# A change to a kernel

A Trainium2 kernel in raw Bass. Each change is traced through the code before it is run; then its result is given, and at the end why.

## The inputs

From the reference program:

~~~python
kernel_name = 'mk_decoder_preln_d2_seqx_r8_4ebad8'
~~~

The reference program's inputs, by name, type and shape:

~~~text
x: float32 [2, 512, 128]
ctx_1024: float32 [2, 154, 128]
mask_BxS_bf1: bool [2, 512]
mask_1x1xSxS2_bk1: bool [1, 1, 512, 154]
L0_attn_wq: float32 [128, 128]
L0_attn_bq: float32 [128]
L0_attn_wk: float32 [128, 128]
L0_attn_bk: float32 [128]
L0_attn_wv: float32 [128, 128]
L0_attn_bv: float32 [128]
L0_attn_wo: float32 [128, 128]
L0_attn_bo: float32 [128]
L0_xattn_sWq: float32 [4, 128, 512]
L0_xattn_sWk: float32 [4, 128, 512]
L0_xattn_sWv: float32 [4, 128, 512]
L0_xattn_sWo: float32 [4, 512, 128]
L0_xattn_sbo: float32 [4, 128]
L0_xattn_sg: float32 [4, 128]
L0_xattn_cWq: float32 [4, 128, 512]
L0_xattn_cWk: float32 [4, 128, 512]
L0_xattn_cWv: float32 [4, 128, 512]
L0_xattn_cWo: float32 [4, 512, 128]
L0_xattn_cbo: float32 [4, 128]
L0_xattn_cg: float32 [4, 128]
L0_xattn_fW1: float32 [4, 128, 512]
L0_xattn_fb1: float32 [4, 512]
L0_xattn_fW2: float32 [4, 512, 128]
L0_xattn_fb2: float32 [4, 128]
L0_xattn_fg: float32 [4, 128]
L0_xattn_g_out: float32 [128]
L0_ffn_Wr: float32 [128, 8]
L0_ffn_br: float32 [8]
L0_ffn_W1: float32 [8, 128, 512]
L0_ffn_b1: float32 [8, 512]
L0_ffn_W2: float32 [8, 512, 128]
L0_ffn_b2: float32 [8, 128]
L1_attn_W_q: float32 [128, 128]
L1_attn_b_q: float32 [128]
L1_attn_W_k: float32 [128, 128]
L1_attn_b_k: float32 [128]
L1_attn_W_v: float32 [128, 128]
L1_attn_b_v: float32 [128]
L1_attn_W_a: float32 [128, 128]
L1_attn_b_a: float32 [128]
L1_xattn_Wq: float32 [128, 128]
L1_xattn_bq: float32 [128]
L1_xattn_Wk: float32 [128, 128]
L1_xattn_bk: float32 [128]
L1_xattn_Wv: float32 [128, 128]
L1_xattn_bv: float32 [128]
L1_xattn_Wo: float32 [128, 128]
L1_xattn_bo: float32 [128]
L1_ffn_gate_w: float32 [8, 128]
L1_ffn_w_up: float32 [8, 384, 128]
L1_ffn_w_down: float32 [8, 128, 192]
L1_ffn_sg_gate: float32 [192, 128]
L1_ffn_sg_up: float32 [192, 128]
L1_ffn_sg_down: float32 [128, 192]
~~~

## The kernel

This version passes the check below. Parts that the changes do not touch are left out, as marked.

~~~python
import concourse.bass as bass
from concourse import mybir
from contextlib import ExitStack
F32 = mybir.dt.float32
BF16 = mybir.dt.bfloat16
F32R = mybir.dt.float32r
U8 = mybir.dt.uint8
ALU = mybir.AluOpType
ACT = mybir.ActivationFunctionType
AX = mybir.AxisListType
P = 128
B, S, D = 2, 512, 128
NT = B * S
TB = S // P
TILES = B * TB
# ... lines 16 to 18 left out
LAYERS, HEADS, DH = 4, 8, 64
PAIRS = HEADS // 2
INNER = HEADS * DH
FF, FCH = 512, 512 // P
# ... lines 23 to 28 left out
SCALE = DH ** -0.5
# ... lines 30 to 32 left out
LAYER = dict(
    var_ready=6, rstd_ready=6, normed=6, hT_full=6, hT_ready=6, y_free=6,
# ... lines 35 to 39 left out
    out_full=6, y_ready=6, up_full=8, up_ready=8,
    w_self=80, w_sout=16, w_cross=80, w_cout=16, w_ff1=16, w_ff2=16, w_small=32, dve_step=72,
# ... lines 42 to 58 left out
class Seen:
    def __init__(self):
        self.n, self.turn, self.per = {}, None, {}
    def at(self, sem, n):
        per = self.per.get(sem.name, 0) if self.turn is not None else 0
        return n + self.turn * per if per else n
    def now(self, sem):
        return self.at(sem, self.n[sem.name])
    def expect(self, sem, k=1):
        self.n[sem.name] = self.n.get(sem.name, 0) + k
        return self.n[sem.name]
    def next(self, sem, k=1):
        return self.at(sem, self.expect(sem, k))
# ... lines 72 to 80 left out
def decoder(nc, a, out):
    ctx = ExitStack()
    with ctx:
# ... lines 84 to 90 left out
        nx = sb("nx", [P, TILES, D])
# ... lines 92 to 111 left out
        rec = nx[:, TB:TILES, :].rearrange("p t d -> p (t d)")
# ... lines 113 to 122 left out
        cv = sb("cv", [P, INNER]); co = sb("co", [P, PAIRS, D])
        f1 = sb("f1", [P, FF]); f2 = sb("f2", [P, FCH, D])
        lcol = sb("lcol", [P, 3 + FCH])
# ... lines 126 to 183 left out
        gdn.append(co[0:HP, 0:2, :])
        GS = probs[0:HP, 0, :, :].rearrange("p (b c) n -> p b c n", b=B)
        GA = probs[0:HP, 1, :, :].rearrange("p (b c) n -> p b c n", b=B)
        class q:
            const = sem("const")
# ... lines 189 to 207 left out
            normed = sem("normed")
            hT_full = sem("hT_full")
            hT_ready = sem("hT_ready")
# ... lines 211 to 245 left out
            y_ready = sem("y_ready")
            up_full = sem("up_full")
            up_ready = sem("up_ready")
# ... lines 249 to 301 left out
            dve_step = sem("dve_step")
# ... lines 303 to 311 left out
        def _(sp):
# ... lines 313 to 329 left out
            def load_small(l):
                sp.dma_start(lcol[:, :], a["lcol"][l]).then_inc(q.w_small, 16)
# ... lines 332 to 340 left out
            def load_cout(l):
                sp.dma_start(co[:, :, :], a["cWo"][l].rearrange("(c p) n -> p c n", p=P)).then_inc(q.w_cout, 16)
# ... lines 343 to 367 left out
            with sp.Fori(0, LAYERS - 1) as l:
                see.enter(l, LAYER)
# ... lines 370 to 373 left out
                wait_alone(q.y_ready, see.at(q.y_ready, B))
# ... lines 375 to 379 left out
                wait_alone(q.y_ready, see.at(q.y_ready, 2 * B))
                load_cout(l + 1)
                wait_alone(q.up_ready, see.at(q.up_ready, B * FCH))
                wait_alone(q.y_free, see.at(q.y_free, 3 * B))
                load_small(l + 1)
                wait_alone(q.y_ready, see.at(q.y_ready, 3 * B))
                load_ff(l + 1)
                see.leave(LAYERS - 1)
            see.enter(LAYERS - 1, LAYER)
# ... lines 389 to 391 left out
            sp.wait_ge(q.y_ready, LAYERS * LAYER["y_ready"])
# ... lines 393 to 441 left out
        def _(pool):
            see = Seen()
            g = nc.gpsimd
            g.memset(ident[:, :], 0.0)
            g.memset(triu[:, :], 1.0)
            g.memset(ones64[:, :], 1.0)
            g.memset(neghalf[:, :], -0.5)
            g.memset(ones[:, :], 1.0).then_inc(q.pool_step, 1)
            pool.wait_ge(q.pool_step, see.next(q.pool_step))
            g.affine_select(out=ident[:, :], in_=ident[:, :], compare_op=ALU.not_equal, fill=1.0, base=0,
                            pattern=[[-1, P]], channel_multiplier=1).then_inc(q.pool_step, 1)
            g.affine_select(out=once64[:, :], in_=ones64[:, :], compare_op=ALU.is_ge, fill=0.0, base=-(P - C2),
                            pattern=[[0, DH]], channel_multiplier=1).then_inc(q.const, 1)
            g.affine_select(out=triu[:, :], in_=triu[:, :], compare_op=ALU.is_ge, fill=0.0, base=0,
                            pattern=[[1, P]], channel_multiplier=-1).then_inc(q.const, 1)
            pool.wait_ge(q.pool_step, see.next(q.pool_step))
            g.tensor_copy(identb[:, :], ident[:, :]).then_inc(q.const, 1)
            def power():
                pool.wait_ge(q.var_ready, see.next(q.var_ready))
                b = (see.n["var_ready"] - 1) % B
                g.tensor_tensor(rstd[:, b * TB:(b + 1) * TB], var[:, b * TB:(b + 1) * TB],
                                neghalf[:, 0:TB], ALU.pow).then_inc(q.rstd_ready, 1)
            def add_bias(k, b):
                pool.wait_ge(q.normed, see.next(q.normed))
                if b == 0:
                    pool.wait_ge(q.w_small, see.now(q.w_small))
                v = y[:, b * TB:(b + 1) * TB, :]
                g.tensor_tensor(v, v, lrow[:, k:k + 1, :].broadcast_to([P, TB, D]), ALU.add).then_inc(q.y_free, 1)
            def rope_sum(w):
                pool.wait_ge(q.roped, see.next(q.roped))
                r = rot[:, (see.n["roped"] - 1) % 2]
                g.tensor_tensor(r[:, 0, 0:w], r[:, 0, 0:w], r[:, 1, 0:w], ALU.add).then_inc(q.rope_ready, 1)
            def sum_tile(u, k):
                to = acc[:, u % 2, :, :]
                pool.wait_ge(q.probs_ready, see.at(q.probs_ready, 2 * (u * TB + k + 1)))
                if k == 1 and u >= 2:
                    pool.wait_ge(q.den_full, see.at(q.den_full, u - 1))
                if k > 1:
                    pool.wait_ge(q.summed, see.now(q.summed))
# ... lines 481 to 500 stand in the diff
                    for k in range(1, TB):
                        sum_tile(u, k)
                power()
                for k in range(1, TB):
                    sum_tile(5, k)
                add_bias(1, 0)
                for k in range(1, TB):
                    rope_sum(B * C)
                    sum_tile(6, k)
                rope_sum(B * C)
                for _ in range(2):
                    rope_sum(S)
                power()
                rope_sum(S)
# ... lines 515 to 523 stand in the diff
            g.memset(QA[:, :], 0.0).then_inc(q.kst_one, 1)
            pool.wait_ge(q.kst_one, 1)
            g.memset(Kst[DH:P, :, :], 0.0).then_inc(q.kst_one, 1)
            pool.wait_ge(q.kst_one, 2)
            g.memset(Kst[0:DH, :, :], 1.0).then_inc(q.kst_one, 1)
            norm_powers()
        @block.vector
        def _(dve):
            see = Seen()
            v = nc.vector
            def link(ins):
                ins.then_inc(q.dve_step, 1)
                dve.wait_ge(q.dve_step, see.next(q.dve_step))
            def alone():
                if see.turn is not None:
                    dve.sem_inc(q.dve_passed, 1)
            def norm_stats(b, src, rms):
                ts = range(b * TB, (b + 1) * TB)
                w = slice(b * TB, (b + 1) * TB)
                for t in ts:
                    ins = v.bn_stats(stats[:, t, :], src[:, t, :])
                link(ins)
                alone()
                for t in ts:
                    ins = v.bn_aggr(mv[:, t, :], stats[:, t, :])
                link(ins)
                if rms:
                    link(v.tensor_tensor(var[:, w], mv[:, w, 0], mv[:, w, 0], ALU.mult))
                    link(v.tensor_tensor(var[:, w], var[:, w], mv[:, w, 1], ALU.add))
                    v.tensor_scalar(var[:, w], var[:, w], 1.0e-16, None, ALU.max).then_inc(q.var_ready, 1)
                else:
                    v.tensor_scalar(var[:, w], mv[:, w, 1], 1.0e-5, None, ALU.add).then_inc(q.var_ready, 1)
            def norm_scale(b, src, dst, rms, last=q.normed):
                dve.wait_ge(q.rstd_ready, see.next(q.rstd_ready))
                for t in range(b * TB, (b + 1) * TB):
                    if rms:
                        ins = v.tensor_scalar(dst[:, t, :], src[:, t, :], rstd[:, t:t + 1], None, ALU.mult)
                    else:
                        ins = v.tensor_scalar(dst[:, t, :], src[:, t, :], mv[:, t, 0:1], rstd[:, t:t + 1],
                                              ALU.subtract, ALU.mult)
                ins.then_inc(last, 1)
            def norm(src, dst, rms=False, last=q.normed):
                for b in range(B):
                    norm_stats(b, src, rms)
                for b in range(B):
                    norm_scale(b, src, dst, rms, last)
# ... lines 570 to 574 left out
            def linear_attention():
                for b in range(B):
                    w = slice(b * S, (b + 1) * S)
                    for k in range(2):
# ... lines 579 to 581 left out
                        v.tensor_scalar(elu[:, k, 1, :], src[:, :], col, 0.0, ALU.add, ALU.max).then_inc(q.dve_step, 1)
                        see.expect(q.dve_step)
# ... lines 584 to 602 left out
            def rope(w, batches, first=None):
                see.expect(q.proj_full)
                dve.wait_ge(q.proj_full, see.now(q.proj_full))
                n = see.n["proj_full"] - 1
                if first is None:
# ... lines 608 to 626 left out
            def maximum_self(u, i):
# ... lines 628 to 633 left out
                see.expect(q.max_done)
            def maximum_cross(u, i):
# ... lines 636 to 640 left out
                see.expect(q.max_done)
            def shifts(first, heads, done, ready, clamp=None):
                dve.wait_ge(done, see.now(done))
                to, m = shift[:, :, 0:heads], mx[:, :, first:first + heads]
                if clamp is None:
# ... lines 646 to 653 left out
            def normalise(u, tiles):
                b, j = u // PAIRS, u % PAIRS
                see.expect(q.weighed, tiles)
                if direct(b, j, tiles):
                    dve.wait_ge(q.weighed, see.now(q.weighed))
                else:
                    dve.wait_ge(q.den_full, see.next(q.den_full))
                i = 4 + 2 * (j % 2)
                n = see.expect(q.heads_ready) - 1
                if n:
                    dve.wait_ge(q.heads_ready, see.at(q.heads_ready, n))
                link(v.reciprocal(rec, bank[i + 1][:, :]))
                v.tensor_tensor(AT[:, j, b * S:(b + 1) * S], bank[i][:, :], rec, ALU.mult).then_inc(q.heads_ready, 1)
            def residual(b):
                dve.wait_ge(q.out_full, see.next(q.out_full))
                dve.wait_ge(q.y_free, see.next(q.y_free))
                w = y[:, b * TB:(b + 1) * TB, :]
                v.tensor_tensor(w, bank[6 + b][:, :].rearrange("p (t d) -> p t d", d=D), w, ALU.add).then_inc(q.y_ready, 1)
                see.expect(q.y_ready)
            def pair_shifts(u):
                shifts(u % PAIRS * 2, 2, q.max_done, q.shift_ready)
            def pair_shifts_turned(u):
                shifts_turned(4, u % 2, q.shiftT_full, q.shiftT_ready, bank[0])
            def begin_cross(u, k):
                def keys(j):
                    rope(B * C, True, 0)
                def keys_low(j):
                    lows(KHLc, j, slice(0, B * C))
                if (u, k) == (4, TB - 1):
                    dve.wait_ge(q.y_ready, see.now(q.y_ready))
                    norm_stats(0, y, True)
                elif (u, k) == (5, 2):
                    norm_scale(0, y, nx, True)
                elif (u, k) == (6, 0):
                    keys(0)
                elif (u, k) == (6, 1):
                    keys(1)
                elif (u, k) == (6, 2):
                    keys_low(0)
                    keys(2)
                elif (u, k) == (6, 3):
                    keys_low(1)
                elif (u, k) == (7, 0):
                    keys(3)
# ... lines 698 to 703 stand in the diff
                        if k == TURN[tiles] and u + 1 < UNITS:
                            pair_shifts_turned(u + 1)
                        if u == PAIRS and k == CONTRACT[tiles]:
                            residual(0)
                        if tiles == 2 and k == 0 and u:
                            normalise(u - 1, tiles)
                        if u + 2 < UNITS:
                            for i in quota(tiles, k):
# ... lines 712 to 724 stand in the diff
                    if n:
                        lows(*units[n - 1])
                for h in range(HEADS):
                    if h == 6:
                        pair_shifts_turned(0)
                    for i in (2 * h, 2 * h + 1):
                        maximum_self(h // PAIRS, i % HEADS)
                    if h % PAIRS == PAIRS - 1:
                        pair_shifts(h // PAIRS)
                    rope(S, False)
                    lows(*units[2 * PAIRS + h - 1])
                lows(*units[-1])
                attend(maximum_self, TB)
                units = [(QHL, j, slice(b * S, (b + 1) * S)) for b in range(B) for j in range(PAIRS)]
                rope(S, False)
                rope(S, False)
                lows(*units[0])
                residual(1)
                dve.wait_ge(q.y_ready, see.now(q.y_ready))
                norm_stats(1, y, True)
                rope(S, False)
                lows(*units[1])
                norm_scale(1, y, nx, True)
                for n in range(PAIRS - 1, 2 * PAIRS):
                    if n == 2 * PAIRS - 1:
                        pair_shifts_turned(0)
                    if n >= PAIRS:
                        for i in range(2):
                            maximum_cross(n // 2 - 2, n % 2 * 2 + i)
                        if n % 2:
                            pair_shifts(n // 2 - 2)
                    rope(S, False)
                    lows(*units[n - 1])
                lows(*units[-1])
# ... lines 759 to 768 stand in the diff
                t4 = tri8[:, :, :].unsqueeze(1).broadcast_to([P, TILES, E, E])
                link(v.tensor_tensor(cmp1, a4, b4, ALU.is_gt))
                link(v.tensor_tensor(cmp2, a4, b4, ALU.is_equal))
                link(v.tensor_tensor(cmp2, cmp2, t4, ALU.mult))
                link(v.tensor_tensor(cmp1, cmp1, cmp2, ALU.add))
                link(v.tensor_reduce(cnt, cmp1, AX.X, ALU.add))
                link(v.tensor_tensor(cmp1, cmp1, a4, ALU.mult))
                link(v.tensor_reduce(csum, cmp1, AX.X, ALU.add))
            def softmax_of(src):
                link(v.tensor_reduce(row, src, AX.X, ALU.max))
                v.tensor_tensor(centred, src, row.unsqueeze(2).broadcast_to([P, TILES, E]),
                                ALU.subtract).then_inc(q.route_min, 1)
                dve.wait_ge(q.route_exp, see.next(q.route_exp))
            def share(t, src):
                link(v.tensor_reduce(row, src, AX.X, ALU.add))
                link(v.reciprocal(row, row))
                return v.tensor_tensor(t, src, row.unsqueeze(2).broadcast_to([P, TILES, E]), ALU.mult)
            def route0():
                dve.wait_ge(q.router_full, see.next(q.router_full))
                v.tensor_copy(logits, bank[0][:, 0:TILES * E].rearrange("p (t e) -> p t e", e=E)).then_inc(q.logits_read, 1)
                dve.wait_ge(q.logits_read, see.next(q.logits_read))
                softmax_of(logits)
                link(share(ex, ex))
                rank(ex)
                link(v.tensor_scalar(csum, csum, 0.8, None, ALU.is_lt))
                link(v.tensor_scalar(cnt, cnt, 1.5, None, ALU.is_lt))
                link(v.tensor_tensor(keep, csum, cnt, ALU.max))
                v.tensor_tensor(gate0, ex, keep, ALU.mult).then_inc(q.gate_ready, 1)
                for b in range(B):
                    dve.wait_ge(q.gateT_full, see.next(q.gateT_full))
                    v.tensor_copy(gateT[:, b * S:(b + 1) * S], bank[1 + b][0:E, :]).then_inc(q.gateT_ready, 1)
            def route1():
                dve.wait_ge(q.router_full, see.next(q.router_full))
                v.tensor_copy(logits, bank[0][:, 0:TILES * E].rearrange("p (t e) -> p t e", e=E)).then_inc(q.logits_read, 1)
                dve.wait_ge(q.logits_read, see.next(q.logits_read))
                rank(logits)
                softmax_of(logits)
                link(v.tensor_scalar(cnt, cnt, 2.5, None, ALU.is_lt))
                link(v.tensor_tensor(ex, ex, cnt, ALU.mult))
                link(share(gate1, ex))
            def gated(full, ready, gate, e):
                for b in range(B):
                    dve.wait_ge(full, see.next(full))
                    for t in range(TB):
                        w = x[:, b * TB + t, :]
                        sc = 1.0 if gate is None else gate[:, b * TB + t, bass.ds(e, 1)]
# ... lines 815 to 817 left out
                    see.expect(ready)
                    dve.wait_ge(ready, see.now(ready))
# ... lines 820 to 852 left out
            def split(dst, src, bias, scale, n):
                f = SPL[:, 0:n]
                link(v.tensor_scalar(f, src, bias, scale, ALU.add, ALU.mult))
# ... lines 856 to 859 left out
            def last_attention():
# ... lines 861 to 876 left out
                def maximum(i):
# ... lines 878 to 882 left out
                    see.expect(q.xm_done)
# ... lines 884 to 893 left out
                def xresidual(b):
# ... lines 895 to 897 left out
                    see.expect(q.x_ready)
# ... lines 899 to 901 left out
                shifts_turned(2 * H1, 0, q.xshT_full, q.xshT_ready, bank[0])
                for b in range(B):
                    for u in range(H1 // 2):
                        if b and u == 0:
                            divide(H1 // 4 - 1)
                        if b and u == 2:
                            xresidual(0)
                        if u >= 3 and u % 2:
                            divide((u - 3) // 2)
                        if b == 0 and u < len(XQUOTA):
                            for i in range(sum(XQUOTA[:u]), sum(XQUOTA[:u + 1])):
                                maximum(i)
                            if u == len(XQUOTA) - 1:
                                shifts(0, H1, q.xm_done, q.xsh_ready, GUARD)
                        if b == 0 and u == XTURN:
                            shifts_turned(2 * H1, 1, q.xshT_full, q.xshT_ready, bank[0])
                divide(H1 // 4 - 1)
                xresidual(1)
                dve.wait_ge(q.x_ready, see.now(q.x_ready))
            def glu_products():
                for b in range(B):
                    for c in range(2):
                        dve.wait_ge(q.glu_act, see.next(q.glu_act))
                        dve.wait_ge(q.glu_up_full, see.next(q.glu_up_full))
                        v.tensor_tensor(GA[:, b, c, :], GS[:, b, c, :], bank[2 * c + 1][0:HP, :],
                                        ALU.mult).then_inc(q.glu_ready, 1)
            see.expect(q.const, CONSTS)
            dve.wait_ge(q.x_in, see.next(q.x_in, 16))
            dve.wait_ge(q.const, see.now(q.const))
            norm(x, nx)
            masks()
            dve.wait_ge(q.ctx_full, see.next(q.ctx_full))
            v.tensor_copy(ctxT[:, :], bank[2][:, 0:B * C]).then_inc(q.ctx_ready, 1)
            dve.wait_ge(q.maskT_full, see.next(q.maskT_full))
            v.tensor_copy(maskT[:, :, :], bank[3][:, :].bitcast(BF16).rearrange("p (a c) -> p a c", a=2)).then_inc(q.maskT_ready, 1)
            dve.wait_ge(q.small_in, see.next(q.small_in, 144))
            dve.wait_ge(q.w_early, see.next(q.w_early, 32))
            linear_attention()
# ... lines 940 to 951 stand in the diff
                link(v.tensor_tensor(x[:, w, :], x[:, w, :], nx[:, w, :], ALU.add))
            norm(x, nx)
            route0()
            for b in range(B):
                dve.wait_ge(q.bias_full, see.next(q.bias_full))
                w = slice(b * TB, (b + 1) * TB)
                v.tensor_tensor(x[:, w, :], bank[6 + b][:, :].rearrange("p (t d) -> p t d", d=D), x[:, w, :],
                                ALU.add).then_inc(q.x_ready, 1)
                dve.wait_ge(q.x_ready, see.next(q.x_ready))
            with dve.Fori(0, E // 2) as i:
                see.enter(i, EXPERTS0)
                for k in range(2):
                    gated(q.moe_down_full, q.moe_x_ready, gate0, i * 2 + k)
                see.leave(E // 2)
            norm(x, nx)
            decayed()
            norm(x, nx)
            last_attention()
            norm(x, nx)
            route1()
            with dve.Fori(0, E // 2) as i:
                see.enter(i, EXPERTS1)
                for k in range(2):
                    glu_products()
                    gated(q.glu_down_full, q.glu_x_ready, gate1, i * 2 + k)
                see.leave(E // 2)
            glu_products()
            gated(q.glu_down_full, q.glu_x_ready, None, 0)
        @block.scalar
        def _(act):
            see = Seen()
            c = nc.scalar
            def input_of(b, i, gamma):
                act.wait_ge(q.hT_full, see.next(q.hT_full))
                c.activation(hT[:, b * S:(b + 1) * S], bank[i][:, :], ACT.Copy, scale=gamma).then_inc(q.hT_ready, 1)
            def inputs(gamma=1.0):
                for b in range(B):
                    input_of(b, 6 + b, gamma)
# ... lines 990 to 999 left out
            def begin_cross(u, k):
                s = u * TB + k - (6 * TB + 2)
                if 0 <= s < PAIRS:
                    high(KHLc, s, slice(0, B * C))
                elif s == PAIRS:
                    cross_values(0)
                elif s == PAIRS + 1:
                    cross_values(1)
            def cross_values(t):
                values(Vc[:, t, :], t % 2, once64[:, 0:1] if t % 2 else 1.0)
            def exps(tiles, masked):
                for u in range(B * PAIRS * tiles):
# ... lines 1012 to 1015 left out
                            act.wait_ge(q.summed, see.at(q.summed, (TB - 1) * pair + max(k, 1)))
                    for e in range(2):
                        act.wait_ge(q.scores_full, see.next(q.scores_full))
                        t = u // (PAIRS * tiles) * TB + u % tiles
                        bias = maskcol[:, t:t + 1] if masked else 0.0
                        c.activation(ring[:, 2 * (u % 4) + e, :], bank[2 + e][:, :], ACT.Exp,
                                     bias=bias, scale=SCALE).then_inc(q.probs_ready, 1)
                    see.expect(q.weighed)
                    if tiles == TB:
                        begin_cross(u // TB, u % TB)
            see.expect(q.const, CONSTS)
            inputs()
            for b in range(B):
                for k in range(2):
                    act.wait_ge(q.lin_min, see.next(q.lin_min))
                    c.activation(elu[:, k, 0, :], elu[:, k, 0, :], ACT.Exp).then_inc(q.lin_exp, 1)
            for b in range(B):
                act.wait_ge(q.gelu_full, see.next(q.gelu_full))
                c.activation(g0[:, b * S:(b + 1) * S], bank[6 + b][:, :], ACT.Gelu_apprx_tanh).then_inc(q.gelu_ready, 1)
            act.wait_ge(q.mask_ready, see.next(q.mask_ready))
            act.wait_ge(q.const, see.now(q.const))
            with act.Fori(0, LAYERS) as l:
                see.enter(l, LAYER)
                act.wait_ge(q.w_small, see.next(q.w_small, 32))
                inputs(lcol[:, 0:1])
                for b in range(B):
                    for n in range(2 * PAIRS):
                        high(QHL if n // PAIRS else KHL, n % PAIRS, slice(b * S, (b + 1) * S))
                        if b:
                            values(Vs[:, n, :], 6 + n % 2)
                exps(TB, True)
                for t in (2, 3):
                    cross_values(t)
                input_of(0, 0, lcol[:, 1:2])
                for j in range(PAIRS - 1):
                    high(QHL, j, slice(0, S))
                input_of(1, 1, lcol[:, 1:2])
                high(QHL, PAIRS - 1, slice(0, S))
# ... lines 1054 to 1061 stand in the diff
                                     bias=lcol[:, 3 + k:4 + k]).then_inc(q.up_ready, 1)
                see.leave(LAYERS)
            inputs()
            act.wait_ge(q.route_min, see.next(q.route_min))
            c.activation(ex, centred, ACT.Exp).then_inc(q.route_exp, 1)
            with act.Fori(0, E // 2) as i:
                see.enter(i, EXPERTS0)
                for k in range(2):
                    w = (q.w_expert0, q.w_expert1)[k]
                    act.wait_ge(w, see.next(w, 48))
                    for b in range(B):
                        for j in range(F0CH):
                            act.wait_ge(q.moe_up_full, see.next(q.moe_up_full))
                            c.activation(probs[:, b, j, :], bank[2 + j][:, :], ACT.Relu,
                                         bias=eb1[k][:, j:j + 1]).then_inc(q.moe_up_ready, 1)
                see.leave(E // 2)
            inputs()
            for b in range(B):
                w = slice(b * S, (b + 1) * S)
                act.wait_ge(q.decay_full, see.next(q.decay_full))
                c.activation(AG[:, w], bank[3][:, :], ACT.Sigmoid, bias=cols[:, 5:6]).then_inc(q.act_step, 1)
                act.wait_ge(q.act_step, see.next(q.act_step))
                c.activation(AG[:, w], AG[:, w], ACT.Copy, bias=1.0e-6).then_inc(q.act_step, 1)
                act.wait_ge(q.act_step, see.next(q.act_step))
                c.activation(LG[:, w], AG[:, w], ACT.Ln).then_inc(q.log_ready, 1)
                act.wait_ge(q.sums_ready, see.next(q.sums_ready))
                c.activation(EX[:, w], CS[:, w], ACT.Exp).then_inc(q.decay_ready, 1)
            inputs()
            def turned_copy():
                act.wait_ge(q.xo_full, see.next(q.xo_full))
                c.activation(OXT, bank[6][:, :], ACT.Copy).then_inc(q.xoT_ready, 1)
            for b in range(B):
                for u in range(H1 // 2 + 1):
                    if u < H1 // 2:
                        if b or u >= 2:
                            act.wait_ge(q.xpv_full, b * H1 // 2 + u - 1)
                        for n in range(4):
                            act.wait_ge(q.xs_full, see.next(q.xs_full))
# ... lines 1100 to 1109 left out
            inputs()
# ... lines 1111 to 1124 left out
        def _(pe):
# ... lines 1126 to 1128 left out
            def lend(banks, sem):
                n = see.expect(sem)
# ... lines 1131 to 1136 left out
            def input_of(b, i):
                pe.wait_ge(q.normed, see.next(q.normed))
                pe.wait_ge(reader[i], see.at(reader[i], read_at[i]))
                for t in range(TB):
                    ins = turn(bank[i][:, t * P:(t + 1) * P], nx[:, b * TB + t, :], ident[:, :])
                ins.then_inc(q.hT_full, 1)
                lend([i], q.hT_ready)
            def inputs():
                for b in range(B):
                    input_of(b, 6 + b)
# ... lines 1147 to 1150 left out
            def hT_wait(b):
                pe.wait_ge(q.hT_ready, see.at(q.hT_ready, see.n["hT_ready"] - (B - 1 - b)))
            def pair(w, wrot, j, rhs, n, i=None):
                if i is None:
# ... lines 1155 to 1196 left out
            def weigh(b, j, k, tiles, vals, ready):
# ... lines 1198 to 1202 left out
                first, last = k == 0, k == tiles - 1
                for ones_too in range(1 + direct(b, j, tiles)):
                    for e in range(2):
# ... lines 1206 to 1209 left out
                        ins = mm(bank[i + ones_too][DH * e:DH * e + DH, :], lhs,
                                 ring[:, 2 * ((j * tiles + k) % 4) + e, :], start=first, stop=last)
                ins.then_inc(q.weighed, 1)
                see.expect(q.weighed)
                if last and direct(b, j, tiles):
                    lend([i, i + 1], q.heads_ready)
            def sum_up(b, j):
# ... lines 1217 to 1221 left out
                see.expect(q.den_full)
# ... lines 1223 to 1228 left out
            def begin_cross(u, k):
                if (u, k) == (6, 0):
                    pe.wait_ge(q.w_cross, see.next(q.w_cross, 80))
                if (u, k) in ((6, 0), (6, 1), (6, 2), (7, 0)):
                    pair(ck, ckr, k if u == 6 else 3, ctxT[:, :], B * C, 0)
                elif u == 7:
                    cross_values(k - 1)
            def attend(maximum, tiles, kt, per_batch, step, vals, w):
                for u in range(UNITS):
                    b, j = u // PAIRS, u % PAIRS
                    pe.wait_ge(q.shiftT_ready, see.now(q.shiftT_ready))
                    swap = (q.swap0, q.swap1)[u % 2]
                    pe.wait_ge(swap, see.next(swap, 32))
                    for k in range(tiles):
# ... lines 1243 to 1247 left out
                        if u == 0 and k == 1:
                            pe.wait_ge(q.v_ready, see.now(q.v_ready))
                        if k:
                            weigh(b, j, k - 1, tiles, vals, before)
                        elif u:
                            weigh((u - 1) // PAIRS, (u - 1) % PAIRS, tiles - 1, tiles, vals, before)
                        if u == PAIRS and k == CONTRACT[tiles]:
                            pe.wait_ge(q.heads_ready, see.now(q.heads_ready))
# ... lines 1256 to 1259 left out
                        if tiles == TB:
                            begin_cross(u, k)
# ... lines 1262 to 1264 left out
            def contract_heads(w):
                pe.wait_ge(q.heads_ready, see.now(q.heads_ready))
                contract(1, lambda c, t: AT[:, c, t * P:(t + 1) * P], w, PAIRS)
            def contract(b, lhs, w, chunks):
# ... lines 1269 to 1274 left out
                lend([6 + b], q.y_ready)
            see.expect(q.const, CONSTS)
            pe.wait_ge(q.const, see.now(q.const))
# ... lines 1278 to 1289 left out
            inputs()
            pe.wait_ge(q.w_early, see.next(q.w_early, 32))
            pe.wait_ge(q.small_in, see.next(q.small_in, 144))
            for b in range(B):
                hT_wait(b)
# ... lines 1295 to 1307 left out
            see.expect(q.normed, 2)
            drain()
            with pe.Fori(0, LAYERS) as l:
                see.enter(l, LAYER)
                see.expect(q.w_small, 32)
                pe.wait_ge(q.w_self, see.next(q.w_self, 80))
                inputs()
                for b in range(B):
                    hT_wait(b)
                    low0 = see.n.get("qk_ready", 0)
                    for h in range(HEADS):
                        w, wr_ = (wk, wkr) if h < PAIRS else (wq, wqr)
                        pair(w, wr_, h % PAIRS, hT_of(b), S)
                        if b:
                            pe.wait_ge(q.qk_ready, see.at(q.qk_ready, PAIRS + h // PAIRS + 1 + low0))
                            if h == 6:
                                pair_shifts_turn()
                            for i in (2 * h, 2 * h + 1):
                                max_self(h // PAIRS, i % HEADS)
                            value_tile(hT_tile(h), wv, 6 + h % 2)
                see.expect(q.qk_ready, 4 * PAIRS)
                see.expect(q.rope_ready, 4 * PAIRS)
                pe.wait_ge(q.w_sout, see.next(q.w_sout, 16))
                attend(max_self, TB, KHL, S, P, Vs, wo)
                cross_values(3)
                input_of(0, 0)
                pe.wait_ge(q.hT_ready, see.now(q.hT_ready))
                for j in range(PAIRS):
                    pair(cq, cqr, j, hT_of(0), S)
                    if j == 1:
                        contract_heads(wo)
                queries0 = see.n["qk_ready"] + PAIRS
                input_of(1, 1)
                pe.wait_ge(q.hT_ready, see.now(q.hT_ready))
                for j in range(PAIRS):
                    pair(cq, cqr, j, hT_of(1), S)
                    pe.wait_ge(q.qk_ready, see.at(q.qk_ready, queries0 + j // 2 + 1))
                    if j == PAIRS - 1:
                        pair_shifts_turn()
                    for i in range(2):
                        max_cross(j // 2, j % 2 * 2 + i)
                see.expect(q.qk_ready, 3 * PAIRS)
# ... lines 1350 to 1368 stand in the diff
            def router(w, bias):
                pe.wait_ge(reader[0], see.at(reader[0], read_at[0]))
                for t in range(TILES):
                    if t % TB == 0:
                        hT_wait(t // TB)
                    o = bank[0][:, t * E:(t + 1) * E]
                    ins = mm(o, hT_tile(t), w, start=True, stop=not bias)
                    if bias:
                        ins = mm(o, ones[:, :], lrow8[:, :], start=False, stop=True)
                ins.then_inc(q.router_full, 1)
                lend([0], q.logits_read)
            inputs()
            router(wr[:, 0, :], True)
            pe.wait_ge(q.gate_ready, see.next(q.gate_ready))
            for b in range(B):
                pe.wait_ge(reader[1 + b], see.at(reader[1 + b], read_at[1 + b]))
                for t in range(TB):
                    ins = turn(bank[1 + b][0:E, t * P:(t + 1) * P], gate0[:, b * TB + t, :], ident[:, :])
                ins.then_inc(q.gateT_full, 1)
                lend([1 + b], q.gateT_ready)
            for b in range(B):
                pe.wait_ge(q.gateT_ready, see.at(q.gateT_ready, b + 1))
                pe.wait_ge(reader[6 + b], see.at(reader[6 + b], read_at[6 + b]))
                for t in range(TB):
                    ins = mm(bank[6 + b][:, t * P:(t + 1) * P], gateT[:, b * S + t * P:b * S + (t + 1) * P], b2e[:, :],
                             start=True, stop=True)
                ins.then_inc(q.bias_full, 1)
                lend([6 + b], q.x_ready)
            drain()
            with pe.Fori(0, E // 2) as i:
                see.enter(i, EXPERTS0)
                for k in range(2):
                    w = (q.w_expert0, q.w_expert1)[k]
                    pe.wait_ge(w, see.next(w, 48))
                    for b in range(B):
                        for j in range(F0CH):
                            pe.wait_ge(reader[2 + j], see.at(reader[2 + j], read_at[2 + j]))
                            mm(bank[2 + j][:, :], ew1[k][:, j * P:(j + 1) * P], hT_of(b), start=True, stop=True)\
                                .then_inc(q.moe_up_full, 1)
                            lend([2 + j], q.moe_up_ready)
                    for b in range(B):
# ... lines 1410 to 1420 left out
            inputs()
            for b in range(B):
                hT_wait(b)
# ... lines 1424 to 1435 left out
                pe.wait_ge(q.qkv_ready, see.now(q.qkv_ready))
# ... lines 1437 to 1449 left out
            inputs()
# ... lines 1451 to 1454 left out
            for b in range(B):
                hT_wait(b)
# ... lines 1457 to 1505 left out
            def xgather():
                pe.wait_ge(q.xn_ready, see.now(q.xn_ready))
# ... lines 1508 to 1511 left out
            def xproject():
                pe.wait_ge(q.xoT_ready, see.now(q.xoT_ready))
# ... lines 1514 to 1547 left out
            inputs()
            router(wr[:, 1, :], False)
            def glu(up, down):
                for b in range(B):
                    hT_wait(b)
# ... lines 1553 to 1571 left out
            for b in range(B):
                hT_wait(b)
# ... lines 1574 to 1582 left out
def kernel(**inputs):
# ... lines 1584 to 1586 left out
    def arr(name):
        return np.ascontiguousarray(np.asarray(inputs[name]))
    def half_swapped(w):
        w = w.reshape(LAYERS, D, HEADS, DH)
        return np.concatenate([w[..., 16:32], w[..., 0:16], w[..., 32:]], axis=-1).reshape(LAYERS, D, INNER)
# ... lines 1592 to 1595 left out
    fb1 = arr("L0_xattn_fb1").reshape(LAYERS, FCH, P).transpose(0, 2, 1)
    arrays = dict(
# ... lines 1598 to 1605 left out
        lcol=np.concatenate(gam + [fb1], axis=2),
# ... lines 1607 to 1638 left out
~~~

## The check

Each version is built for the chip and then run in the instruction-level simulator with its race detector on. The run must end, and the outputs must be finite and agree with the reference within bounds. A version can fail by a data race, a semaphore race, a deadlock, NaN or inf, wrong values, a read of memory that it has not written, or a refusal by the build. The simulator fills memory that was never written with NaN and refuses most reads of bytes that still belong to an earlier tile.

## Change 1, to the kernel above

~~~diff
--- before.py
+++ after.py
@@ -481,20 +481,19 @@
                 g.tensor_tensor(to, ring[:, 0:2, :] if k == 1 else to, ring[:, 2 * k:2 * k + 2, :],
                                 ALU.add).then_inc(q.summed, 1)
                 see.expect(q.summed)
-            def norm_powers(bias=None):
+            def norm_powers():
                 for b in range(B):
                     power()
-                if bias is not None:
-                    for b in range(B):
-                        add_bias(bias, b)
             norm_powers()
             see.expect(q.normed, 2)
             norm_powers()
             see.expect(q.normed, 2)
+            norm_powers()
             with pool.Fori(0, LAYERS) as l:
                 see.enter(l, LAYER)
                 see.expect(q.w_small, 32)
-                norm_powers(0)
+                for b in range(B):
+                    add_bias(0, b)
                 for _ in range(4 * PAIRS):
                     rope_sum(S)
                 for u in range(5):
@@ -515,9 +514,11 @@
                 add_bias(1, 1)
                 for _ in range(2 * PAIRS - 3):
                     rope_sum(S)
-                norm_powers(2)
+                for b in range(B):
+                    power()
+                    add_bias(2, b)
+                norm_powers()
                 see.leave(LAYERS)
-            norm_powers()
             norm_powers()
             norm_powers()
             norm_powers()
@@ -698,6 +699,12 @@
                     keys_low(2)
                 elif (u, k) == (7, 2):
                     keys_low(3)
+            def begin_ff(u, k):
+                if (u, k) == (5, 0):
+                    dve.wait_ge(q.y_ready, see.now(q.y_ready))
+                    norm_stats(0, y, True)
+                elif (u, k) == (6, 0):
+                    norm_scale(0, y, nx, True)
             def attend(maximum, tiles):
                 for u in range(UNITS):
                     for k in range(tiles):
@@ -712,13 +719,12 @@
                                 maximum(u + 2, i)
                             if k == tiles - 1:
                                 pair_shifts(u + 2)
-                        if tiles == TB and u >= PAIRS:
-                            begin_cross(u, k)
+                        if u >= PAIRS:
+                            (begin_cross if tiles == TB else begin_ff)(u, k)
                         if tiles == TB and k == 1 and u:
                             normalise(u - 1, tiles)
                 normalise(UNITS - 1, tiles)
             def layer():
-                norm(y, nx, True)
                 units = [(t, j, slice(b * S, (b + 1) * S)) for b in range(B) for t in (KHL, QHL) for j in range(PAIRS)]
                 for n in range(2 * PAIRS):
                     rope(S, False)
@@ -759,10 +765,13 @@
                 attend(maximum_cross, 2)
                 residual(1)
                 dve.wait_ge(q.y_ready, see.now(q.y_ready))
-                norm(y, nx, True)
+                norm_stats(1, y, True)
+                norm_scale(1, y, nx, True)
                 for b in range(B):
                     residual(b)
-                dve.wait_ge(q.y_ready, see.now(q.y_ready))
+                    dve.wait_ge(q.y_ready, see.now(q.y_ready))
+                    norm_stats(b, y, True)
+                    norm_scale(b, y, nx, True)
             def rank(lg):
                 a4 = lg.unsqueeze(2).broadcast_to([P, TILES, E, E])
                 b4 = lg.unsqueeze(3).broadcast_to([P, TILES, E, E])
@@ -940,12 +949,13 @@
             norm(x, y, last=q.normed)
             see.expect(q.normed, 4)
             dve.wait_ge(q.normed, see.now(q.normed))
+            norm(y, nx, True)
             with dve.Fori(0, LAYERS) as l:
                 see.enter(l, LAYER)
                 layer()
                 see.leave(LAYERS)
-            norm(y, nx, True, last=q.dve_step)
-            dve.wait_ge(q.dve_step, see.next(q.dve_step, 2))
+            see.expect(q.normed, LAYERS * LAYER["normed"] + 2)
+            dve.wait_ge(q.normed, see.now(q.normed))
             for b in range(B):
                 w = slice(b * TB, (b + 1) * TB)
                 link(v.tensor_tensor(nx[:, w, :], nx[:, w, :], brow[:, 0:1, :].broadcast_to([P, TB, D]), ALU.mult))
@@ -1054,8 +1064,8 @@
                 for j in range(PAIRS):
                     high(QHL, j, slice(S, 2 * S))
                 exps(2, False)
-                inputs(lcol[:, 2:3])
-                for b in range(B):
+                for b in range(B):
+                    input_of(b, b, lcol[:, 2:3])
                     for k in range(FCH):
                         act.wait_ge(q.up_full, see.next(q.up_full))
                         c.activation(probs[:, b, k, :], bank[2 + k][:, :], ACT.Gelu,
@@ -1350,19 +1360,19 @@
                 see.expect(q.rope_ready, 3 * PAIRS)
                 pe.wait_ge(q.w_cout, see.next(q.w_cout, 16))
                 attend(max_cross, 2, KHLc, C, C2, Vc, co)
-                contract_heads(co)
                 pe.wait_ge(q.w_ff1, see.next(q.w_ff1, 16))
                 pe.wait_ge(q.w_ff2, see.next(q.w_ff2, 16))
-                inputs()
-                for b in range(B):
-                    hT_wait(b)
+                for b in range(B):
+                    input_of(b, b)
+                    pe.wait_ge(q.hT_ready, see.now(q.hT_ready))
                     for k in range(FCH):
                         pe.wait_ge(reader[2 + k], see.at(reader[2 + k], read_at[2 + k]))
                         mm(bank[2 + k][:, :], f1[:, k * P:(k + 1) * P], hT_of(b), start=True, stop=True)\
                             .then_inc(q.up_full, 1)
                         lend([2 + k], q.up_ready)
-                for b in range(B):
-                    pe.wait_ge(q.up_ready, see.at(q.up_ready, see.n["up_ready"] - (B - 1 - b) * FCH))
+                    if b == 0:
+                        contract_heads(co)
+                    pe.wait_ge(q.up_ready, see.now(q.up_ready))
                     contract(b, lambda k, t: probs[:, b, k, (t % TB) * P:(t % TB + 1) * P], f2, FCH)
                 drain()
                 see.leave(LAYERS)
~~~

### Trace

1. The hunks, in order.
- Pool helper: `norm_powers` loses its bias form. One extra `norm_powers()` goes before the layer loop, and the loop now starts with `add_bias(0, b)`. Touches `var_ready`, `rstd_ready`, `normed`, `y_free`, `y`, `lrow`.
- Pool loop end: `power(); add_bias(2, b)` per half, then `norm_powers()`. One `norm_powers()` after the loop goes.
- Vector `begin_ff`: the half-0 statistics at (5,0), and the scale of `nx[:, 0:TB]` at (6,0).
- Vector `attend`: dispatches to `begin_cross` or `begin_ff`. The opening `norm(y, nx, True)` of `layer` is removed.
- Vector layer tail: half 1 only after `residual(1)`. Each FF residual is followed by the next norm of its half.
- Vector around the loop: `norm(y, nx, True)` before it. After it, the norm that counted on `dve_step` is replaced by a wait on `normed`.
- Scalar FF: `input_of(b, b, lcol[:, 2:3])`, banks 0 and 1.
- Tensor FF: per-half input, up and down products. `contract_heads(co)` moves behind the first half's up products.

2. Pool against Vector inside the loop. `power` takes its half from `(see.n["var_ready"] - 1) % B`. Per layer the Vector engine makes var increments in the order cross 0, cross 1, ff 0, ff 1, end 0, end 1. Pool runs `power()` twice in the self part, twice in the FF loop and twice in the last `norm_powers()`. That makes 6, matching `var_ready=6`, with alternating halves. Pre-loop there are now three norms of two on each side. After the loop Pool loses one pair, as the Vector engine loses its final norm. The pairing holds.

3. Does `add_bias` wait for the right norm? On Pool `see.n["normed"]` is 4 before the loop. The first two waits are 5+6l and 6+6l. Vector increments before the loop are 2 for `norm(x, nx)`, 2 for `norm(x, y)` and 2 for the new `norm(y, nx, True)`, so 6. In layer l the increments are 7..12 plus 6l. `add_bias(0, b)` meets 5, 6 at l=0 and 11, 12 at l=1, which are the previous layer's end norms. `add_bias(1, b)` meets 7, 8 and `add_bias(2, b)` meets 9, 10. The in-place update of `y` always follows the norm that reads it. `y_free` comes out in the order of the six residuals.

4. Can the early `norm_scale(0, ...)` at (6,0) strike `rec`? `rec = nx[:, TB:TILES, :]` is the upper half only, and the early scale writes tiles 0..3. The upper half is written after `attend` has returned from `normalise(UNITS - 1, tiles)` and `residual(1)` has waited for `out_full`, which follows `contract_heads`' wait on `heads_ready`. Disjoint, then ordered.

5. Is there a cycle in the cross tail? Vector at (5,0) waits for its own y_ready from `residual(0)` at u=4. At (6,0) it waits for `rstd_ready`, and Pool has only five rope sums before that power, fed by ropes that precede the cross attend. The Tensor engine reaches `input_of(0, 0)` after its attend and waits for normed 9, given at (6,0). It then issues the up products and `contract_heads(co)`, which lets `residual(1)` go, then normed 10, then `input_of(1, 1)`. `add_bias(2, 0)` needs only 9, and `add_bias(2, 1)` only 10. No cycle shows.

6. The constant `dve_step=72`. An rms `norm_stats` links four times. The old layer had six such calls, and the new one has two cross, two ff and two end calls, also six. The old final norm's two increments leave together with `see.next(q.dve_step, 2)`. Consistent. Any wait on `dve_passed` would be in lines left out.

7. FF banks. `input_of(b, b)` on both engines uses banks 0 and 1, with the `reader` wait printed in `input_of`. Up products go to banks 2..5 under `reader` waits. `pe.wait_ge(q.up_ready, see.now(...))` for half 0 sees 4 of 8, exactly the first half's increments. The Scalar order, input b then four gelus, matches.

8. Now `normed` on the Tensor queue beyond the loop. Before the loop it counts 2 in `inputs()` and 2 in `see.expect(q.normed, 2)`, so 4. In the loop it counts `inputs()`, `input_of(0, 0)`, `input_of(1, 1)` and the FF pair, 6 per layer. After four layers the count is 4 + 24 = 28. Its loop waits in layer 0 are 5..10, and in layer 3 they are 23..28. All fit the Vector increments: 5, 6 are the pre-loop norm, and 27, 28 are layer 3's FF norm.

9. After the loop, what has the Vector engine posted? It is 6 + 24 = 30, since layer 3's end norm posts 29 and 30. The new code states the same number: 4 plus `see.expect(q.normed, LAYERS * LAYER["normed"] + 2)` gives 30. Formerly that last norm used `last=q.dve_step`, so the next norm, `norm(x, nx)` before `route0()`, posted 29 and 30. It now posts 31 and 32.

10. Does the Tensor side skip the two extra counts? The last hunk shows its loop ending in `drain()` and `see.leave(LAYERS)`, directly followed by `def router`, then `inputs()`. No `see.expect(q.normed, 2)` is there. The body of `leave` is left out, but its per-layer scaling rests on the unchanged `normed=6`, and the Tensor queue consumes 6 per layer as before. So `input_of(0, 6)` waits for `see.next(q.normed)` = 29, and `input_of(1, 7)` for 30. Layer 3's end norm meets both.

11. What then touches `nx`? The Vector engine, past 30, runs `link(v.tensor_tensor(nx[:, w, :], nx[:, w, :], brow..., ALU.mult))`, later adds `nx` into `x`, and then `norm(x, nx)` rewrites all of it. The Tensor queue meanwhile runs `turn(bank[i]..., nx[:, b * TB + t, :], ident[:, :])`. Its other wait, `reader[6]`, concerns the bank's reader and is met by the final y_ready. Nothing between the brow multiply and the `norm(x, nx)` writes waits for these transposes, and the transposes wait for none of those writes. The Trainium skill's overview says engines run in parallel and synchronise only through semaphores. Reads and writes of `nx` are therefore unordered.

12. Could the shift cause a hang first? Waiting for a number two too low never blocks. Later `inputs()` calls are early by one norm as well, so the same fault repeats in the decayed, last-attention and router stages. The values would also be wrong, since the router would be fed the final layer norm instead of the norm of `x`.

13. Weighing. The layer loop's reordering closes on counts, halves and aliases. The fault is the Tensor queue's count of `normed` after the loop, 28 where 30 have been posted. It leaves the router's transposes of `nx` unordered with Vector writes on every schedule. With the race detector on, this is expected to be reported as a data race before any output comparison.

Verdict before the run: it fails with a data race (chance of passing: 4 in 100).

### Result

The version failed with a data race.

~~~text
RaceCondition: Single-core race (core 0)
WRITE(nx) without proper synchronization with prior op READ(nx) which is PE instruction #3347, but this WRITE is only synchronized with PE instructions through #3346.
Prior Instruction I-9586 :  PE Matmult wait:S[const]>=3 out=[dt.float32@bank6_set:[[512, 128], [1, 128]]] in=[dt.float32@ident_set:[[128, 128], [1, 128]], dt.float32@nx_set:[[1024, 128], [1, 128]]] start_tensor_calc=True stop_tensor_calc=True is_transpose=True tile_size=(128, 128) tile_position=(0, 0) 
Current Instruction I-3580 : DVE TensorTensor wait:S[normed]>=30 out=[dt.float32@nx_set:[[1024, 128], [1, 512]]] in=[dt.float32@nx_set:[[1024, 128], [1, 512]], dt.float32@brow_set:[[384, 128], [0, 4], [1, 128]]] op=AluOpType.mult  update:S[dve_step]++1
~~~

## Trying a fix

Steps 8 to 11 found this fault. The message's PE Matmult into bank6 is the router stage's transpose of `nx`, released at 29 rather than 31; the DVE TensorTensor behind `normed` >= 30 is the `brow` multiply. The Tensor queue must skip layer 3's two end-norm counts, once, before `router`.

~~~diff
--- before.py
+++ after.py
@@ -1377,4 +1377,5 @@
                 drain()
                 see.leave(LAYERS)
+            see.expect(q.normed, 2)
             def router(w, bias):
                 pe.wait_ge(reader[0], see.at(reader[0], read_at[0]))
~~~

With 28 counted by the end of the loop and 2 skipped, the router's inputs wait for 31 and 32, the two increments of `norm(x, nx)`, and every later input shifts with them. Vector posts both without needing the Tensor queue, so no cycle appears. The loop's own counts stay 5 to 28. What remains is risk in left-out lines: the use of `dve_passed`, or a second fault hidden by this first one. Chance of passing: 85 in 100.

The patched version passed the check.

The run confirms that skipping two counts cures the fault; the patched version was not run on a chip. The line adds only the order that the router's inputs and the later inputs need, keeps every part of the change and gives up no overlap that correct data allowed. The pass also met the forecast's open risk in left-out lines, `dve_passed` included.

## Why change 1 failed

An engine that skips another engine's increments of a shared semaphore has to count them, or its next wait is met by an older one. The rule comes from the code's counts and the message. Before the change, the final layer norm ran after the loop with `last=q.dve_step`, so it posted no `normed` and the Tensor queue had nothing to skip.

The Trainium skill's architecture overview says engines run in parallel and unsynchronised access to the same memory is a real hazard, so a chip could transpose the wrong stage of `nx` (not run).

The trace in hindsight. The verdict was right, and steps 8 to 11 decided it; the message names the pair that step 11 gave, the router's transposes of `nx` and the `brow` multiply. Recounted, the other numbers hold: five rope sums, four links in each of six norm calls, 4 of 8 `up_ready`. Step 12's claim that the router "would be fed the final layer norm" was not run; a late transpose might meet partly updated `nx`. Step 11's claim that the wait on `reader[6]` is met by the final `y_ready` is not borne out: the message's Matmult carries a wait on `const` >= 3, and the body of `drain()`, which may reset the readers, is left out. Neither wait orders the transposes against the writes of `nx` after the loop, so the verdict does not change. Step 10 leaned on the left-out body of `leave`, and step 6 left `dve_passed` open. The patched version differs by the one skip on the Tensor queue, and its pass shows that the loop's reordering in steps 2 to 7 meets the check.

To carry over. When a norm or any other step is moved and starts to post a shared semaphore, as here into a loop, recount that semaphore on every engine that waits on it, up to its first wait after the added increments, including engines that do not use the result. A wait whose target is too low is released early and cannot by itself cause a hang, so here it shows as a race.
